# Graph attention, linear attention and sliced attention over 6,250 nodes

A Trainium2 kernel in raw Bass, and a series of changes to it. Each change is traced through the code, then its result is given.

The printed parts of the kernel first give each of 100,000 edges a rank among the edges of its tile of `R` = 125 nodes, then run the graph layer and two attention stages. For ranking, four column chunks from `CHUNKS` are each walked over `T` = 50 tiles in groups of `H` = 5. The vector engine writes a tile's mask, scan and product into slots of `masks`, `scanned` and `pick`. The tensor engine adds each `pick` slot into a PSUM bank, and the scalar engine copies the last scan column into `first` for the next chunk. The semaphores `masked`, `scanned_s`, `picked`, `added` and `carried` order these steps.

## The inputs

The reference program's inputs, by name, type and shape:

~~~text
x: float32 [6250, 256]
src: int32 [100000]
dst: int32 [100000]
L0_gnn_W_layer: float32 [256, 256]
L0_gnn_b_layer: float32 [256]
L0_gnn_w_a1: float32 [1, 256]
L0_gnn_b_a1: float32 [1]
L0_gnn_w_a2: float32 [1, 256]
L0_gnn_b_a2: float32 [1]
L0_mix_wq: float32 [256, 256]
L0_mix_bq: float32 [256]
L0_mix_wk: float32 [256, 256]
L0_mix_bk: float32 [256]
L0_mix_wv: float32 [256, 256]
L0_mix_bv: float32 [256]
L0_mix_wo: float32 [256, 256]
L0_mix_bo: float32 [256]
L0_ffn_W_fx: float32 [256, 512]
L0_ffn_b_fx: float32 [512]
L0_ffn_W_x: float32 [256, 512]
L0_ffn_b_x: float32 [512]
L0_ffn_W_slice: float32 [64, 64]
L0_ffn_b_slice: float32 [64]
L0_ffn_W_q: float32 [64, 64]
L0_ffn_W_k: float32 [64, 64]
L0_ffn_W_v: float32 [64, 64]
L0_ffn_W_out: float32 [512, 256]
L0_ffn_b_out: float32 [256]
L0_ffn_temperature: float32 [1, 8, 1, 1]
~~~

## The kernel

This version passes the check below. Parts that the changes do not touch are left out, as marked.

~~~python
from contextlib import ExitStack
import concourse.bass as bass
from concourse import mybir
F32 = mybir.dt.float32
I32 = mybir.dt.int32
BF16 = mybir.dt.bfloat16
U8 = mybir.dt.uint8
ALU = mybir.AluOpType
ACT = mybir.ActivationFunctionType
AX = mybir.AxisListType.X
N = 6250
D = 256
E = 100000
R = 125
T = N // R
DC = D // 128
EP = 125
EJ = E // EP
TW = D + 2
Q = 17
CH = Q * 128
ITEMS = T + E // CH + 1
U = 3
TAIL = T % U or U
ITEMS += (TAIL - ITEMS) % U
MIN_ROUNDS, MAX_ROUNDS = (T - TAIL) // U, (ITEMS - TAIL) // U
NOBODY = 200
CHUNKS = (0, 80, 240, 480, EJ)
CW = max(hi - lo for lo, hi in zip(CHUNKS, CHUNKS[1:]))
H = 5
TA = 26
SB = 40
HEADS = 8
HD = D // HEADS
FH = 8
G = 64
INNER = FH * G
IC = INNER // 128
EPS = 1e-5
LN_EPS = 1e-5
NORM_EPS = 1e-6
SLICE_SCALE = G ** -0.5
class Arena:
    def __init__(self, tensor, start, end):
        self.tensor, self.at, self.end = tensor, start, end
    def take(self, partitions, *shape, dtype=F32):
        n = 1
        for s in shape:
            n *= s
        words = n if dtype in (F32, I32) else (n + 1) // 2 if dtype == BF16 else (n + 3) // 4
        assert self.at + words <= self.end, (self.at, words, self.end)
        ap = self.tensor[0:partitions, self.at:self.at + words]
        self.at += words
        if dtype != F32:
            ap = ap.bitcast(dtype)
        if len(shape) == 2:
            ap = ap.rearrange("p (a b) -> p a b", a=shape[0])
        if len(shape) == 3:
            ap = ap.rearrange("p (a b c) -> p a b c", a=shape[0], b=shape[1])
        return ap
def bass_gps(nc, x, src, dst, gnn_W, gnn_b, gnn_wa1, gnn_ba1, gnn_wa2, gnn_ba2,
# ... lines 62 to 64 left out
    with ctx:
        def sem(name):
            return ctx.enter_context(nc.semaphore(name))
        def row(v):
            return v.rearrange("(a d) -> a d", a=1)
        bank = [ctx.enter_context(nc.psum_tensor(f"bank{i}", [128, 512], F32)) for i in range(8)]
        X = ctx.enter_context(nc.sbuf_tensor("X", [R, T, D], F32))
        BIG_W = T * INNER
        REST_W = 14400
        big = ctx.enter_context(nc.sbuf_tensor("big", [128, BIG_W], F32))
        rest = ctx.enter_context(nc.sbuf_tensor("rest", [128, REST_W], F32))
        table = nc.dram_tensor("node_table", [N, TW], F32, kind="Internal").ap()
        slots = nc.dram_tensor("edge_slots", [(ITEMS) * CH, 2], I32, kind="Internal").ap()
# ... lines 78 to 84 left out
        is_same = keep.take(R, ITEMS)
        rounds = keep.take(1, 1, dtype=I32)
        WT = keep.take(128, DC, D)
        gb_row = keep.take(1, D)
        a2min = keep.take(128, 1)
        rest_at = keep.at
        with ExitStack() as _:
            a = Arena(rest, rest_at, REST_W)
            payload = a.take(EP, EJ, 2, dtype=I32)
            place = a.take(EP, EJ, dtype=I32)
            before = a.take(128, 128)
            iota_i = a.take(128, 128, dtype=I32)
            counts = a.take(EP, T)
            signs = a.take(EP, TA + 1)
            below = a.take(EP, TA)
            first = a.take(EP, T)
            total = a.take(EP, T)
            chunks = a.take(EP, T)
            begun = a.take(EP, T)
            chunks_i = a.take(EP, T, dtype=I32)
            item_row = a.take(EP, ITEMS)
            in_use = a.take(1, MAX_ROUNDS)
            scal = a.take(1, 4)
            iota2 = a.take(128, ITEMS)
            iota2_i = a.take(128, ITEMS, dtype=I32)
            zero_row = a.take(1, 512)
            masks = a.take(EP, H, CW, dtype=U8)
            pick = a.take(EP, H, CW)
            b = Arena(big, 0, T * D)
            is_tile = b.take(EP, 2, EJ, dtype=U8)
            side = b.take(EP, 2, EJ, dtype=BF16)
            srci = b.take(EP, EJ, dtype=I32)
            dsti = b.take(EP, EJ, dtype=I32)
            srcf = b.take(EP, EJ)
            tile_i = b.take(EP, EJ, dtype=I32)
            tile_f = b.take(EP, EJ)
            scanned = b.take(EP, H, CW)
            one_row = b.take(EP, EJ)
            cmp = b.take(EP, ITEMS, T)
            empty = b.take(128, Q, 2, dtype=I32)
            edges_in, x_in, slots_empty = sem("edges_in"), sem("x_in"), sem("slots_empty")
            pool_made, empty_made = sem("pool_made"), sem("empty_made")
            rk = sem("rank_step")
            counted, prefixed, flags = sem("counted"), sem("prefixed"), sem("flags")
            to_count, signed = sem("to_count"), sem("signed")
            masked, scanned_s, picked, added = sem("masked"), sem("scanned"), sem("picked"), sem("added")
            carried, chunk_psum, place_ready = sem("carried"), sem("chunk_psum"), sem("place_ready")
            same_head = a.take(128, 128)
            slot_buf = a.take(EP, 2, SB, dtype=I32)
            edge_buf = a.take(EP, 2, SB, 2, dtype=I32)
            stats = a.take(R, T, 6)
            mean, var, rstd, shift = a.take(R, T), a.take(R, T), a.take(R, T), a.take(R, T)
            xn = a.take(R, 2, TW)
            xnT = a.take(128, 2, DC, R)
            kb, km, ks = a.take(R, D), a.take(R, D), a.take(R, D)
# ... lines 140 to 143 left out
            QT = b.take(128, DC, N)
            wq, wk, wv, wo = (b.take(128, DC, D) for _ in range(4))
            W = b.take(128, DC, D)
# ... lines 147 to 156 left out
            M = b.take(128, DC, D)
            B = b.take(128, DC, 128)
# ... lines 159 to 169 left out
            with nc.Block() as block:
                @block.sync
                def _(sp):
# ... lines 173 to 179 left out
                    for lo, hi in ((0, 112), (112, R)):
                        sp.dma_start(X[lo:hi], xv[lo:hi]).then_inc(x_in, 16)
                    def chunked(w):
                        return w.rearrange("(c p) n -> p c n", p=128)
                    def column(v):
                        return v.rearrange("(c p) -> p c", p=128)
# ... lines 186 to 195 left out
                    with sp.Fori(0, T // 2) as k:
                        for u in range(2):
                            t = 2 * k + u
                            sp.wait_ge(av_done, 2 * t + 2)
                            sp.dma_start(table[bass.ds(t * R, R), :], xn[:, u]).then_inc(table_out[u], 16)
                    for u in range(2):
                        sp.wait_ge(table_out[u], 16 * (T // 2))
                @block.gpsimd
                def _(pool):
                    pool.iota(iota_i, [[1, 128]], base=0, channel_multiplier=0).then_inc(pool_made, 1)
                    pool.iota(iota2_i, [[1, ITEMS]], base=0, channel_multiplier=0).then_inc(pool_made, 1)
                    pool.memset(ident, 0.0).then_inc(pool_made, 1)
                    pool.memset(before, 1.0).then_inc(pool_made, 1)
                    pool.memset(ones, 1.0).then_inc(pool_made, 1)
# ... lines 210 to 223 left out
                    with pool.Fori(0, EJ // (2 * SB)) as k:
                        for u in range(2):
                            at = (2 * k + u) * SB
                            pool.wait_ge(place_ready, k + 1)
                            pool.wait_ge(scattered[u], 16 * SB * k)
                            pool.tensor_copy(slot_buf[:, u], place[:, bass.ds(at, SB)]).then_inc(copied[u], 1)
                            pool.tensor_copy(edge_buf[:, u], payload[:, bass.ds(at, SB), :]).then_inc(copied[u], 1)
                            pool.wait_ge(copied[u], 2)
                            pool.sem_clear(copied[u])
                            for j in range(SB):
                                pool.indirect_dma_start(
                                    slots, bass.IndirectOffsetOnAxis(ap=slot_buf[:, u, j:j + 1], axis=0),
                                    edge_buf[:, u, j, :], None).then_inc(scattered[u], 16)
                    for u in range(2):
                        pool.wait_ge(scattered[u], 16 * EJ // 2)
                @block.tensor
                def _(pe):
                    pe.wait_ge(pool_made, 7)
                    pe.wait_ge(counted, 3 + T - TA)
                    pe.matmul(bank[0][0:EP, 0:T], before[0:EP, 0:EP], counts, start=True, stop=True)
                    pe.matmul(bank[1][0:EP, 0:T], ones[0:EP, 0:EP], counts, start=True, stop=True).then_inc(prefixed, 1)
                    pe.wait_ge(mix_made, 2)
                    for c, (lo, hi) in enumerate(zip(CHUNKS, CHUNKS[1:])):
                        w = hi - lo
                        sums = bank[4 + c % 2][0:EP, 0:w]
                        if c >= 2:
                            pe.wait_ge(place_ready, CHUNKS[c - 1] // (2 * SB))
                        pe.matmul(sums, zero_row[:, 0:EP], zero_row[:, 0:w], start=True, stop=False,
                                  skip_group_check=True)
                        with pe.Fori(0, T // H) as k:
                            for h in range(H):
                                pe.wait_ge(picked, c * T + H * k + (h + 1))
                                pe.matmul(sums, ident[0:EP, 0:EP], pick[:, h, 0:w], start=False, stop=False,
                                          skip_group_check=True).then_inc(added, 1)
                        pe.matmul(sums, zero_row[:, 0:EP], zero_row[:, 0:w], start=False, stop=True,
                                  skip_group_check=True).then_inc(chunk_psum, 1)
                    pe.wait_ge(weights_in, 16 * 15)
                    for c in range(DC):
                        for o in range(DC):
                            pe.matmul(bank[0][:, 2 * c:2 * c + 2], W[:, o, c * 128:(c + 1) * 128], wa[:, o, :],
                                      start=o == 0, stop=o == DC - 1)
                    for o in range(DC):
                        mm = pe.matmul(bank[0][:, 8:10], gb[:, o:o + 1].to_broadcast([128, 128]), wa[:, o, :],
                                       start=o == 0, stop=o == DC - 1)
                    mm.then_inc(va_psum, 1)
                    for o in range(DC):
                        for c in range(DC):
                            mm = pe.transpose(bank[1][:, (c * DC + o) * 128:(c * DC + o + 1) * 128],
                                              W[:, o, c * 128:(c + 1) * 128], ident)
                    mm.then_inc(va_psum, 1)
                    pe.wait_ge(mix_made, 2)
                    for c in range(DC):
                        pe.matmul(bank[6 + c][:, 0:D + 1], zero_row[:, 0:128], zero_row[:, 0:D + 1], start=True,
                                  stop=False, skip_group_check=True)
                    pe.wait_ge(va_done, 3)
                    def turn(t, u):
                        pe.wait_ge(xn_done, t + 1)
                        for c in range(DC):
                            mm = pe.transpose(bank[0][:, c * R:(c + 1) * R], xn[:, u, c * 128:(c + 1) * 128],
                                              ident[0:R, 0:R])
                        mm.then_inc(xnT_psum, 1)
                    def project(t, u, ahead):
# ... lines 286 to 341 left out
                    def norms(t, u):
                        for c in range(DC):
                            mm = pe.matmul(bank[3 * u][:, c * R:(c + 1) * R], B[:, c, :], QT[:, c, bass.ds(t * R, R)],
                                           start=True, stop=True)
                        mm.then_inc(norm_psum, 1)
                    def mix(t):
                        pe.wait_ge(mixed, t)
                        pe.wait_ge(qn_done, t + 1)
                        for c in range(DC):
                            pe.matmul(bank[1][0:R, 0:D], qn[:, c, :], M[:, c, :], start=c == 0, stop=False)
                        pe.matmul(bank[1][0:R, 0:D], ones[0:1, 0:R], bo, start=False, stop=True).then_inc(mix_psum, 1)
                    norms(0, 0)
                    with pe.Fori(0, T // 2 - 1) as k:
                        for u in range(2):
                            t = 2 * k + u
# ... lines 357 to 361 left out
                    mix(T - 2)
                    mix(T - 1)
                    pe.wait_ge(head_done, 10)
                    pe.transpose(bank[2][0:1, 0:R], mins[0:R, 0:1], ident[0:R, 0:R]).then_inc(head_psum, 1)
                    pe.wait_ge(head_done, 11)
                    pe.matmul(bank[3][:, 0:1], ones[0:1, :], mins[0:1, 1:2], start=True, stop=True).then_inc(head_psum, 1)
                @block.scalar
                def _(act):
                    act.wait_ge(to_count, 2)
                    act.copy(side[:, 0, 0:1], below[:, 0:1]).then_inc(signed, 1)
                    act.copy(side[:, 1, 0:1], below[:, 0:1]).then_inc(signed, 1)
                    with act.Fori(0, TA // 2) as k:
                        for half in range(2):
                            t = 2 * k + half
                            act.wait_ge(signed, t + 1)
                            act.activation(side[:, half, :], tile_f, ACT.Sign, bias=below[:, bass.ds(t, 1)],
                                           accum_out=signs[:, bass.ds(t + 1, 1)]).then_inc(signed, 1)
                    for c, (lo, hi) in enumerate(zip(CHUNKS[:-1], CHUNKS[1:-1])):
                        with act.Fori(0, T // H) as k:
                            for h in range(H):
                                t = H * k + h
                                act.wait_ge(scanned_s, c * T + t + 1)
                                act.copy(first[:, bass.ds(t, 1)], scanned[:, h, hi - lo - 1:hi - lo]).then_inc(carried, 1)
                    act.wait_ge(stats_done, 1)
                    act.activation(rstd, var, ACT.Sqrt).then_inc(std_done, 1)
                    def turned(t, u):
                        act.wait_ge(xnT_psum, t + 1)
                        act.copy(xnT[:, u].rearrange("p c r -> p (c r)"), bank[0][:, 0:DC * R]).then_inc(xnT_done, 1)
                    def k_and_q(t, u, ahead):
                        if ahead:
                            act.wait_ge(q_psum, t)
                            turned(t + 1, 1 - u)
                        act.wait_ge(km_done, t + 1)
                        act.activation(km, km, ACT.Exp).then_inc(ke_done, 1)
                        act.wait_ge(q_done, t)
                        act.wait_ge(qm_done, 2 * t + 2)
                        for c in range(DC):
                            act.activation(qr[:, c, :], bank[3][:, c * R:(c + 1) * R], ACT.Relu,
                                           bias=bq[:, c:c + 1]).then_inc(qe_done, 1)
                        act.activation(qm.rearrange("p c r -> p (c r)"), qm.rearrange("p c r -> p (c r)"),
                                       ACT.Exp).then_inc(qe_done, 1)
                    turned(0, 0)
                    with act.Fori(0, T // 2 - 1) as k:
                        for u in range(2):
                            k_and_q(2 * k + u, u, True)
# ... lines 407 to 409 left out
                def _(dve):
                    n = [0]
                    def step(ins):
                        n[0] += 1
                        ins.then_inc(rk, 1)
                        dve.wait_ge(rk, n[0])
                    dve.wait_ge(pool_made, 5)
                    step(dve.tensor_copy(iota_r, iota_i))
                    step(dve.tensor_copy(iota2, iota2_i))
                    dve.memset(one_row, 1.0).then_inc(counted, 2)
                    dve.wait_ge(edges_in, 32)
                    step(dve.tensor_copy(srcf, srci))
# ... lines 422 to 425 left out
                    dve.memset(signs[:, 0:1], float(EJ)).then_inc(to_count, 1)
                    dve.tensor_scalar(below, iota_r[0:EP, 0:TA], -1.0, -0.5, ALU.mult, ALU.add).then_inc(to_count, 1)
                    with dve.Fori(0, (T - TA) // 2) as k:
                        for half in range(2):
                            t = 2 * k + half
                            dve.wait_ge(counted, t + 1)
                            dve.tensor_scalar(is_tile[:, half, :], tile_f, iota_r[0:EP, bass.ds(t + TA, 1)], 0.0,
                                              ALU.is_equal, ALU.add, accum_out=counts[:, bass.ds(t + TA, 1)]
                                              ).then_inc(counted, 1)
                    dve.wait_ge(signed, TA + 2)
                    step(dve.tensor_tensor(counts[:, 0:TA], signs[:, 0:TA], signs[:, 1:TA + 1], ALU.subtract))
                    dve.tensor_scalar(counts[:, 0:TA], counts[:, 0:TA], 0.5, None, ALU.mult).then_inc(counted, 1)
                    dve.wait_ge(prefixed, 1)
                    step(dve.tensor_copy(first, bank[0][0:EP, 0:T]))
                    step(dve.tensor_copy(total, bank[1][0:EP, 0:T]))
                    step(dve.tensor_scalar(chunks_i, total, 1.0 / CH, 0.5 - 0.5 / CH, ALU.mult, ALU.add))
                    step(dve.tensor_copy(chunks, chunks_i))
                    step(dve.tensor_scalar(chunks, chunks, 1.0, None, ALU.max))
                    step(dve.tensor_tensor_scan(begun, one_row[:, 0:T], chunks, 0.0, ALU.mult, ALU.add))
                    step(dve.tensor_tensor(total, begun, chunks, ALU.subtract))
                    step(dve.tensor_scalar(total, total, float(CH), -1.0, ALU.mult, ALU.add))
                    step(dve.tensor_tensor(first, first, total, ALU.add))
                    dve.memset(pick, 0.0).then_inc(added, H)
                    for c, (lo, hi) in enumerate(zip(CHUNKS, CHUNKS[1:])):
                        w = hi - lo
                        tiles = tile_f[:, lo:hi]
                        if c:
                            dve.wait_ge(carried, c * T)
                        with dve.Fori(0, T // H) as k:
                            g = c * T + H * k
                            dve.wait_ge(picked, g)
                            for h in range(H):
                                dve.tensor_scalar(masks[:, h, 0:w], tiles, iota_r[0:EP, bass.ds(H * k + h, 1)], None,
                                                  ALU.is_equal).then_inc(masked, 1)
                            if hi < EJ:
                                dve.wait_ge(carried, g)
                            for h in range(H):
                                dve.wait_ge(masked, g + (h + 1))
                                dve.tensor_tensor_scan(scanned[:, h, 0:w], one_row[:, 0:w], masks[:, h, 0:w],
                                                       first[:, bass.ds(H * k + h, 1)], ALU.mult,
                                                       ALU.add).then_inc(scanned_s, 1)
                            for h in range(H):
                                dve.wait_ge(scanned_s, g + (h + 1))
                                dve.wait_ge(added, g + (h + 1))
                                dve.tensor_tensor(pick[:, h, 0:w], masks[:, h, 0:w], scanned[:, h, 0:w],
                                                  ALU.mult).then_inc(picked, 1)
                        dve.wait_ge(chunk_psum, c + 1)
                        dve.tensor_copy(place[:, lo:hi], bank[4 + c % 2][0:EP, 0:w]
                                        ).then_inc(place_ready, w // (2 * SB))
                    step(dve.tensor_tensor(cmp, begun.unsqueeze(1).to_broadcast([EP, ITEMS, T]),
                                           iota2[0:EP].unsqueeze(2).to_broadcast([EP, ITEMS, T]), ALU.is_le))
                    step(dve.tensor_reduce(item_row, cmp, AX, ALU.add))
                    dve.memset(is_same[:, 0:1], 0.0).then_inc(flags, 1)
                    dve.memset(is_last[:, 0:1], 0.0).then_inc(flags, 1)
                    dve.memset(item_tile[:, 0:1], 0).then_inc(flags, 1)
                    dve.tensor_tensor(is_same[:, 1:ITEMS], item_row[:, 1:ITEMS], item_row[:, 0:ITEMS - 1],
                                      ALU.is_equal).then_inc(flags, 1)
                    dve.tensor_tensor(is_last[:, 1:ITEMS], item_row[:, 0:ITEMS - 1], item_row[:, 1:ITEMS],
                                      ALU.is_lt).then_inc(flags, 1)
                    dve.tensor_scalar(is_last[:, ITEMS:ITEMS + 1], item_row[:, ITEMS - 1:ITEMS], float(T), None,
                                      ALU.is_lt).then_inc(flags, 1)
                    dve.tensor_scalar(item_tile[:, 1:ITEMS + 1], item_row[0:1], float(T - 1), None,
                                      ALU.min).then_inc(flags, 1)
                    step(dve.tensor_scalar(in_use, iota2[0:1, 0:MAX_ROUNDS], float(U), float(TAIL), ALU.mult, ALU.add))
                    step(dve.tensor_scalar(in_use, in_use, begun[0:1, T - 1:T], None, ALU.is_lt))
                    step(dve.tensor_reduce(scal[:, 0:1], in_use, AX, ALU.add))
                    step(dve.tensor_copy(rounds, scal[:, 0:1]))
                    dve.wait_ge(flags, 7)
                    dve.wait_ge(x_in, 32)
                    with dve.Fori(0, T) as t:
                        dve.bn_stats(stats[:, t, :], X[:, t, :]).then_inc(ra, 1)
                    dve.wait_ge(ra, T)
# ... lines 498 to 518 left out
                    def normalise(t, u):
                        dve.tensor_scalar(xn[:, u, 0:D], X[:, t, :], rstd[:, bass.ds(t, 1)], shift[:, bass.ds(t, 1)],
                                          ALU.mult, ALU.add).then_inc(xn_done, 1)
                    def k_and_q(t, u):
# ... lines 523 to 528 left out
                        dve.wait_ge(kb_done, t + 1)
                        dve.tensor_scalar(km, kb, 0.0, None, ALU.min).then_inc(km_done, 1)
                        dve.wait_ge(q_psum, t + 1)
                        dve.wait_ge(q_done, t)
# ... lines 533 to 537 left out
                        dve.wait_ge(qe_done, 3 * t + 3)
                        dve.tensor_tensor(QT[:, :, bass.ds(t * R, R)], qr, qm, ALU.add).then_inc(q_done, 1)
                    normalise(0, 0)
                    with dve.Fori(0, T // 2 - 1) as k:
# ... lines 542 to 564 left out
                    for c in range(DC):
                        dve.tensor_scalar(B[:, c, :], same_head, kx[:, c, D:D + 1], None, ALU.mult).then_inc(head_done, 1)
                    dve.wait_ge(head_psum, 4)
                    dve.tensor_copy(M.rearrange("p c n -> p (c n)"), bank[3][:, :]).then_inc(head_done, 1)
# ... lines 569 to 575 left out
                    def divide(t):
                        dve.wait_ge(norm_inv, t + 1)
                        dve.tensor_tensor(qn, QT[:, :, bass.ds(t * R, R)], qr, ALU.mult).then_inc(qn_done, 1)
                    def add(t):
                        dve.wait_ge(mix_psum, t + 1)
                        dve.tensor_tensor(X[:, t, :], X[:, t, :], bank[1][0:R, 0:D], ALU.add).then_inc(mixed, 1)
# ... lines 582 to 596 left out
                    dve.wait_ge(head_psum, 6)
                    dve.tensor_scalar(a2min, bank[3][:, 0:1], -1.0, None, ALU.add).then_inc(head_done, 1)
        a = Arena(rest, rest_at, REST_W)
        stats2 = a.take(R, T, 6)
        WL = a.take(128, DC, INNER)
        bL = a.take(R, INNER)
        after_stats = a.at
        with ExitStack() as _:
            b = Arena(big, 0, BIG_W)
            Gt = b.take(128, U, Q * TW)
            V = b.take(128, U, Q, R)
# ... lines 608 to 622 left out
            AGG = a.take(R, D + 1)
            An, AnT, flagT = a.take(R, D + 1), a.take(128, DC, R), a.take(1, R)
            sinv = a.take(R, 1)
            GROUPS = [range(g, min(g + 4, Q)) for g in range(0, Q, 4)]
            NG = len(GROUPS)
            PARTS = [range(8), range(8, Q)]
# ... lines 629 to 639 left out
            SM, SZ, SA = 13, 4, 3
            with nc.Block() as block:
# ... lines 642 to 652 left out
                    def load(i, u):
                        sp.wait_ge(s_score, 3 * i)
                        sp.dma_start(item[:, u, :], view[bass.ds(i, 1)].rearrange("c p f -> (c p) f")
                                     ).then_inc(item_in[u], 16)
# ... lines 657 to 662 left out
                def _(pool):
                    more = pool.value_load(rounds, min_val=MIN_ROUNDS, max_val=MAX_ROUNDS)
                    def gather(k, u):
                        for part, (freed, gathered) in enumerate(((half_used, half_gathered), (used, rest_gathered))):
                            pool.wait_ge(freed[u], k + 1)
                            pool.wait_ge(marked, 2 * (U * k + u) + part)
                            pool.tensor_tensor(mark, iota_r[0:1, 0:1], iota_r[0:1, 0:1], ALU.add).then_inc(marked, 1)
                            if part == 0:
                                pool.wait_ge(item_in[u], 16)
# ... lines 672 to 683 left out
                def _(pe):
# ... lines 685 to 703 left out
                    def upper(ap):
                        return ap.bitcast(BF16).rearrange("p (r w) -> p r w", w=2)[:, :, 1]
# ... lines 706 to 714 left out
                    def turn_largest(i):
                        pe.wait_ge(s_most, i + 1)
                        pe.transpose(bank[bMost][0:R, 0:128], most, ident).then_inc(s_mostT, 1)
                    def spread(i):
                        pe.wait_ge(s_turned, NG * i + 2 * NG)
# ... lines 720 to 725 left out
                    def into_x(i):
                        pe.wait_ge(s_an, SA * i + SA)
                        pe.wait_ge(s_anTc, 2 * i)
                        for c in range(DC):
                            pe.transpose(bank[bAnT][:, c * R:(c + 1) * R], An[:, c * 128:(c + 1) * 128], ident[0:R, 0:R])
                        pe.transpose(bank[bAnT][0:1, 256:256 + R], An[:, D:D + 1], ident[0:R, 0:R]).then_inc(s_anT, 1)
                    def out_x(i):
                        pe.wait_ge(s_anTc, 2 * i + 2)
                        pe.wait_ge(s_x, i)
                        for c in range(DC):
                            pe.matmul(bank[bOut][0:R, 0:D], AnT[:, c, :], WT[:, c, :], start=c == 0, stop=False)
                        pe.matmul(bank[bOut][0:R, 0:D], flagT, gb_row, start=False, stop=True).then_inc(s_out, 1)
                    def sum_edges(i, u, groups):
                        for qs in groups:
# ... lines 740 to 747 left out
                    def step(i, u, ahead):
                        spread(i)
                        if ahead:
                            turn(i + 1, (u + 1) % U)
                        into_x(i)
                        out_x(i)
                        if ahead:
                            turn_largest(i + 1)
                        sum_edges(i, u, GROUPS)
# ... lines 757 to 767 left out
                def _(act):
                    more = act.value_load(rounds, min_val=MIN_ROUNDS, max_val=MAX_ROUNDS)
                    def turned(i):
                        act.wait_ge(s_cm, i)
                        for g, qs in enumerate(GROUPS):
                            w = 128 * len(qs)
                            act.wait_ge(v_turned, NG * i + (g + 1))
                            act.activation(own_T[:, g * 512:g * 512 + w], bank[bT[g % 3]][0:R, 0:256].bitcast(BF16)[:, 0:w],
                                           ACT.Sign).then_inc(s_turned, 1)
                    def turn_sums(i):
                        act.wait_ge(s_anT, i + 1)
                        act.wait_ge(s_out, i)
                        act.copy(AnT.rearrange("p c r -> p (c r)"), bank[bAnT][:, 0:DC * R]).then_inc(s_anTc, 1)
                        act.copy(flagT, bank[bAnT][0:1, 256:256 + R]).then_inc(s_anTc, 1)
                    def step(i, u, ahead):
                        act.wait_ge(s_small, SM * i + SM)
                        act.activation(fade, mo, ACT.Exp).then_inc(s_fade, 1)
                        if ahead:
                            turned(i + 1)
                        turn_sums(i)
                        act.wait_ge(s_z, SZ * i + SZ)
                        act.activation(weight, z, ACT.Exp).then_inc(s_exp, 1)
# ... lines 790 to 797 left out
                def _(dve):
# ... lines 799 to 808 left out
                    dve.memset(AGG, 0.0).then_inc(s_fin, 1)
                    dve.tensor_copy(ident16, ident).then_inc(s_set, 1)
                    dve.memset(new, 0.0).then_inc(s_turned, NG)
                    dve.tensor_scalar(base, A12[:, :, 0], a2min[0:R], None, ALU.add).then_inc(s_fin, 1)
                    dve.wait_ge(s_fin, 2)
                    dve.wait_ge(fw_in, 80)
# ... lines 815 to 823 left out
                    def heads(p):
                        return temp[0:p].unsqueeze(2).to_broadcast([p, FH, G])
                    def split(ap):
                        return ap.rearrange("p (h g) -> p h g", h=FH)
# ... lines 828 to 834 left out
                    def add_sums(i, done, count):
# ... lines 836 to 838 left out
                        dve.wait_ge(s_an, SA * i + 1)
                        dve.tensor_scalar(sinv, AGG[:, D:D + 1], 1e-30, None, ALU.max).then_inc(s_agg, 1)
                        dve.wait_ge(s_agg, i + 1)
                        dve.reciprocal(sinv, sinv).then_inc(s_an, 1)
                        dve.wait_ge(s_an, SA * i + 2)
                        dve.wait_ge(s_anT, i)
                        dve.tensor_scalar(An, AGG, sinv, None, ALU.mult).then_inc(s_an, 1)
                    def add_x(i):
                        tile = dve.value_load(item_tile[0:1, bass.ds(i, 1)], min_val=0, max_val=T - 1)
# ... lines 848 to 852 left out
                    def build(i, u, k):
                        rows = Gt[:, u, :].rearrange("p (q w) -> p q w", q=Q)
                        for part, gathered in enumerate((half_gathered, rest_gathered)):
                            lo, hi = PARTS[part][0], PARTS[part][-1] + 1
                            dve.wait_ge(gathered[u], 16 * (hi - lo) * (k + 1))
                            dve.tensor_scalar(score[:, u, lo:hi], rows[:, lo:hi, D + 1], a2min, None,
                                              ALU.subtract).then_inc(s_score, 1)
# ... lines 860 to 866 left out
                    def largest(i, u):
                        dve.wait_ge(s_v, Q * i + Q)
                        dve.wait_ge(s_mostT, i)
                        dve.tensor_reduce(most, V[:, u].rearrange("p q r -> p r q"), AX, ALU.max).then_inc(s_most, 1)
                    def maxima(i):
                        def small(j, ins):
                            ins.then_inc(s_small, 1)
                            dve.wait_ge(s_small, SM * i + j)
# ... lines 875 to 883 left out
                        small(5, dve.tensor_tensor(zn, own, new, ALU.add))
                        dve.tensor_scalar(cm[:, 0:1], own, 0.0, None, ALU.add).then_inc(s_small, 1)
                        dve.scalar_tensor_tensor(mo, zo, 0.01, zo, ALU.mult, ALU.max).then_inc(s_small, 1)
                        small(8, dve.scalar_tensor_tensor(cm[:, 1:2], zn, 0.01, zn, ALU.mult, ALU.max))
# ... lines 888 to 892 left out
                    def exponents(i, u):
# ... lines 894 to 902 left out
                        dve.wait_ge(s_z, SZ * i + 3)
                        dve.tensor_scalar(z, z, 0.0, None, ALU.min).then_inc(s_z, 1)
                    def weigh(i, u):
                        dve.wait_ge(s_exp, i + 1)
                        for q in range(Q):
                            dve.tensor_scalar(V[:, u, q, :], iota_r[:, 0:R], local[:, u, q:q + 1], weight[:, q:q + 1],
                                              ALU.is_equal, ALU.mult).then_inc(s_w, 1)
                    def step(i, u, k, ahead):
                        maxima(i)
                        if ahead:
                            build(i + 1, (u + 1) % U, k + 1 if u == U - 1 else k)
                        add_sums(i, used[(u - 1) % U], k + 1 if u == 0 else k + 2)
                        exponents(i, u)
                        if ahead:
                            largest(i + 1, (u + 1) % U)
                        dve.wait_ge(s_fade, i + 1)
                        dve.tensor_tensor(keepf, fade, is_same[:, bass.ds(i, 1)], ALU.mult).then_inc(s_fin, 1)
                        weigh(i, u)
                        add_x(i)
# ... lines 922 to 934 left out
        FB, FU = 4, 8
        SW = big[0:R, 0:T * INNER].rearrange("p (t n) -> p t n", t=T)
        with ExitStack() as _:
            var = a.take(R, T)
            y, yT = a.take(R, FU, D + 1), a.take(128, 2, DC, R)
            L = a.take(R, FB, INNER)
# ... lines 941 to 948 left out
            with nc.Block() as block:
                @block.tensor
                def _(pe):
# ... lines 952 to 955 left out
                    def turn(t, u):
                        pe.wait_ge(y_done, t + 1)
                        for c in range(DC):
                            mm = pe.transpose(bank[3 * (u % 2)][:, c * R:(c + 1) * R], y[:, u, c * 128:(c + 1) * 128],
                                              ident[0:R, 0:R])
                        mm.then_inc(yT_psum, 1)
                    def logits(t, u):
                        pe.wait_ge(yT_done, t + 1)
                        for c in range(DC):
                            mm = pe.matmul(bank[1 + u % 2][0:R, :], yT[:, u % 2, c, :], WL[:, c, :], start=c == 0,
                                           stop=c == DC - 1)
                        mm.then_inc(l_psum, 1)
                    def sums(t, u):
                        pe.wait_ge(sw_done, t + 2)
                        for c in range(IC):
                            mm = pe.matmul(bank[4 + c][:, 0:D + 1], L[:, u % FB, c * 128:(c + 1) * 128], y[:, u, :],
                                           start=False, stop=False, skip_group_check=True)
                        mm.then_inc(sum_psum, 1)
                    def step(t, u, ahead):
                        if ahead:
                            pe.wait_ge(yT_done, t + 1)
                            turn(t + 2, (u + 2) % FU)
                        sums(t - 1, (u - 1) % FU)
                        if ahead:
                            pe.wait_ge(l_done, t + 1)
                            logits(t + 2, (u + 2) % FU)
# ... lines 982 to 999 left out
                    def turned(t, u):
                        act.wait_ge(yT_psum, t + 1)
                        act.copy(yT[:, u % 2].rearrange("p c r -> p (c r)"), bank[3 * (u % 2)][:, 0:DC * R]
                                 ).then_inc(yT_done, 1)
                    def exp(t, u):
                        act.wait_ge(l_sub, t + 1)
                        act.activation(L[:, u], L[:, u], ACT.Exp).then_inc(l_exp, 1)
# ... lines 1007 to 1021 left out
                    def keep_sw(t, u):
                        pool.wait_ge(sw_done, t + 2)
                        pool.tensor_copy(SW[:, t, :], L[:, u]).then_inc(sw_kept, 1)
# ... lines 1025 to 1032 left out
                    def step(ins):
                        n[0] += 1
                        ins.then_inc(fs, 1)
                        dve.wait_ge(fs, n[0])
# ... lines 1037 to 1053 left out
                    def split(ap):
                        return ap.rearrange("p (h g) -> p h g", h=FH)
# ... lines 1056 to 1059 left out
                    def normalise(t, u):
                        dve.tensor_scalar(y[:, u, 0:D], X[:, t, :], rstd[:, bass.ds(t, 1)], shift[:, bass.ds(t, 1)],
                                          ALU.mult, ALU.add).then_inc(y_done, 1)
                    def biased(t, u):
                        dve.wait_ge(l_psum, t + 1)
                        dve.tensor_tensor(L[:, u], bank[1 + u % 2][0:R, :], bL, ALU.add).then_inc(l_done, 1)
                    def maxima(t, u):
                        dve.wait_ge(l_done, t + 1)
                        dve.tensor_reduce(top[:, u % 2], split(L[:, u]), AX, ALU.max).then_inc(l_top, 1)
                    def below(t, u):
                        dve.wait_ge(l_top, t + 1)
                        dve.tensor_tensor(split(L[:, u]), split(L[:, u]),
                                          top[:, u % 2].unsqueeze(2).to_broadcast([R, FH, G]),
                                          ALU.subtract).then_inc(l_sub, 1)
                    def totals(t, u):
                        dve.wait_ge(l_exp, t + 1)
                        dve.tensor_reduce(tot[:, u % 2], split(L[:, u]), AX, ALU.add).then_inc(l_tot, 1)
                    def inverse(t, u):
                        dve.wait_ge(l_tot, t + 1)
                        dve.reciprocal(inv[:, u % 2], tot[:, u % 2]).then_inc(l_inv, 1)
                    def divide(t, u):
                        dve.wait_ge(l_inv, t + 1)
                        dve.tensor_tensor(split(L[:, u]), split(L[:, u]),
                                          inv[:, u % 2].unsqueeze(2).to_broadcast([R, FH, G]),
                                          ALU.mult).then_inc(sw_done, 1)
# ... lines 1085 to 1110 left out
        with ExitStack() as _:
# ... lines 1112 to 1120 left out
            P, PT = a.take(G, INNER), sT
# ... lines 1122 to 1125 left out
            with nc.Block() as block:
                @block.sync
                def _(sp):
                    for to, of in ((Wfx, W_fx.rearrange("(c p) n -> p c n", p=128)), (bfx, row(b_fx)), (Wq, W_q), (Wk, W_k),
                                   (Wv, W_v), (Wo, W_out.rearrange("(h c) d -> c h d", h=FH))):
                        sp.dma_start(to, of).then_inc(aw_in, 16)
                def head(h, of=None):
                    return slice(h * G, (h + 1) * G)
                @block.tensor
# ... lines 1135 to 1173 left out
                def _(act):
                    act.wait_ge(ad, 12)
                    act.activation(P, P, ACT.Exp, scale=SLICE_SCALE).then_inc(ae, 1)
# ... lines 1177 to 1179 left out
                    def step(ins):
                        n[0] += 1
                        ins.then_inc(ad, 1)
                        dve.wait_ge(ad, n[0])
                    def split(ap_):
                        return ap_.rearrange("p (h g) -> p h g", h=FH)
# ... lines 1186 to 1222 left out
        with ExitStack() as _:
# ... lines 1224 to 1231 left out
            with nc.Block() as block:
                @block.sync
                def _(sp):
                    sp.dma_start(bout, row(b_out).to_broadcast([R, D])).then_inc(bo_in, 16)
                    with sp.Fori(0, T // 2) as k:
                        for u in range(2):
                            t = 2 * k + u
                            sp.wait_ge(o_done, t + 1)
                            sp.dma_start(out[bass.ds(t * R, R), :], res[:, u]).then_inc(o_out[u], 16)
                    for u in range(2):
                        sp.wait_ge(o_out[u], 16 * (T // 2))
# ... lines 1243 to 1279 left out
                def _(act):
                    def turned(t, u):
                        act.wait_ge(swT_psum, t + 1)
                        act.copy(swT[:, u].rearrange("p c r -> p (c r)"), bank[u][:, 0:IC * R]).then_inc(swT_done, 1)
                    for t in range(2):
                        turned(t, t)
# ... lines 1286 to 1301 left out
_INS = ["x", "src", "dst", "L0_gnn_W_layer", "L0_gnn_b_layer", "L0_gnn_w_a1", "L0_gnn_b_a1", "L0_gnn_w_a2",
# ... lines 1303 to 1305 left out
def kernel(**inputs):
# ... lines 1307 to 1312 left out
    for name in _INS:
        a = _np.ascontiguousarray(inputs[name])
        arrays[f"in_{name}_dram"] = a
        args.append(nc.dram_tensor(f"in_{name}_dram", a.shape, _mybir.dt.from_np(a.dtype), kind="ExternalInput").ap())
    result = nc.dram_tensor("out_dram", (N, D), F32, kind="ExternalOutput").ap()
# ... lines 1318 to 1321 left out
~~~

## The check

Each version is built for the chip and then run in the instruction-level simulator with its race detector on. The run must end, and the outputs must be finite and agree with the reference within bounds. A version can fail by a data race (a PSUM bank conflict among them), a semaphore race, a deadlock, NaN or inf, wrong values, a read of memory that it has not written, or a refusal by the build. The simulator fills memory that was never written with NaN and refuses most reads of bytes that still belong to an earlier tile.

## Change 1, to the kernel above

~~~diff
--- before.py
+++ after.py
@@ -451,23 +451,23 @@
                         tiles = tile_f[:, lo:hi]
                         if c:
                             dve.wait_ge(carried, c * T)
-                        with dve.Fori(0, T // H) as k:
-                            g = c * T + H * k
+                        with dve.Fori(0, T // 2) as k:
+                            g = c * T + 2 * k
                             dve.wait_ge(picked, g)
-                            for h in range(H):
-                                dve.tensor_scalar(masks[:, h, 0:w], tiles, iota_r[0:EP, bass.ds(H * k + h, 1)], None,
+                            for half in range(2):
+                                dve.tensor_scalar(masks[:, half, 0:w], tiles, iota_r[0:EP, bass.ds(2 * k + half, 1)], None,
                                                   ALU.is_equal).then_inc(masked, 1)
                             if hi < EJ:
                                 dve.wait_ge(carried, g)
-                            for h in range(H):
-                                dve.wait_ge(masked, g + (h + 1))
-                                dve.tensor_tensor_scan(scanned[:, h, 0:w], one_row[:, 0:w], masks[:, h, 0:w],
-                                                       first[:, bass.ds(H * k + h, 1)], ALU.mult,
+                            for half in range(2):
+                                dve.wait_ge(masked, g + (half + 1))
+                                dve.tensor_tensor_scan(scanned[:, half, 0:w], one_row[:, 0:w], masks[:, half, 0:w],
+                                                       first[:, bass.ds(2 * k + half, 1)], ALU.mult,
                                                        ALU.add).then_inc(scanned_s, 1)
-                            for h in range(H):
-                                dve.wait_ge(scanned_s, g + (h + 1))
-                                dve.wait_ge(added, g + (h + 1))
-                                dve.tensor_tensor(pick[:, h, 0:w], masks[:, h, 0:w], scanned[:, h, 0:w],
+                            for half in range(2):
+                                dve.wait_ge(scanned_s, g + (half + 1))
+                                dve.wait_ge(added, g + (half + 1))
+                                dve.tensor_tensor(pick[:, half, 0:w], masks[:, half, 0:w], scanned[:, half, 0:w],
                                                   ALU.mult).then_inc(picked, 1)
                         dve.wait_ge(chunk_psum, c + 1)
                         dve.tensor_copy(place[:, lo:hi], bank[4 + c % 2][0:EP, 0:w]
~~~

The change makes the vector engine's rank loop take tiles in pairs, using slots 0 and 1 of `masks`, `scanned` and `pick`, while the tensor and scalar loops keep groups of `H`. Two things are to be checked: whether the `pick` slot that each tensor matmul reads holds that tile's product, and whether the `scanned` slot that `act.copy` reads holds the scan of the tile it carries.

The tensor loop still reads `pick[:, h, 0:w]` with `h` running to 4, so it takes tile 2 from slot 2. The vector engine now puts tile 2's product in slot 0. Slot 2 holds zeros from `dve.memset(pick, 0.0)`, so it is written memory, but the product is lost. The memset also gives `added` 5, so tile 2's wait for 3 passes whether or not matmul 0 has read slot 0. That overwrite is unordered.

`scanned` lies in `big` with five slots, and every scan now targets `scanned[:, half, 0:w]`, slot 0 or 1. In chunk 0 the copies of tiles 0 and 1 read slots 0 and 1 correctly and raise `carried` to 2, which admits the second trip's scans. Tile 2's scan fills slot 0 and makes `scanned_s` 3. That admits `act.copy` for `t` = 2, which reads column 79 of slot 2, where no scan has written.

The unordered `pick` write sits behind tile 3's scan in the vector queue, which the Trainium skill's PSUM page calls strict FIFO. The copy needs no more than tile 2's scan, so although no wait orders the two, it is the one to expect first, and the run stops on unwritten memory in `big`.

Verdict: it reads memory that it has not written, or goes out of bounds.

Result: the version read memory that it had not written, or went out of bounds.

~~~text
RuntimeError: Attempt to read data for sbuf tensor big (id: 7) accessed memory that's uninitialized
~~~

## Change 2, to the kernel above

~~~diff
--- before.py
+++ after.py
@@ -377,11 +377,11 @@
                             act.activation(side[:, half, :], tile_f, ACT.Sign, bias=below[:, bass.ds(t, 1)],
                                            accum_out=signs[:, bass.ds(t + 1, 1)]).then_inc(signed, 1)
                     for c, (lo, hi) in enumerate(zip(CHUNKS[:-1], CHUNKS[1:-1])):
-                        with act.Fori(0, T // H) as k:
-                            for h in range(H):
-                                t = H * k + h
+                        with act.Fori(0, T // 2) as k:
+                            for half in range(2):
+                                t = 2 * k + half
                                 act.wait_ge(scanned_s, c * T + t + 1)
-                                act.copy(first[:, bass.ds(t, 1)], scanned[:, h, hi - lo - 1:hi - lo]).then_inc(carried, 1)
+                                act.copy(first[:, bass.ds(t, 1)], scanned[:, half, hi - lo - 1:hi - lo]).then_inc(carried, 1)
                     act.wait_ge(stats_done, 1)
                     act.activation(rstd, var, ACT.Sqrt).then_inc(std_done, 1)
                     def turned(t, u):
~~~

The change makes the scalar engine's carry loop walk the tiles in pairs and read `scanned` by `half`, while the vector loop still works in groups of `H`. Two things are to be checked: whether `scanned[:, half]` holds tile `t`'s scan when `scanned_s` admits the copy into `first`, and whether the `carried` increments still match every count that the vector engine waits for.

The vector loop scans tile `t` into slot `t` mod 5 and adds one to `scanned_s` for each scan. Before each group's scans, in every chunk but the last, it waits for `carried` to reach `g`, a multiple of 5. The scalar loop now reads slot `t` mod 2. Tiles 0 and 1 agree. For tiles 2, 3 and 4 the copies read slots 0, 1 and 0, which still hold tiles 0, 1 and 0, so `first` receives wrong carries. These copies are still ordered against the scans, so they are wrong values and not yet a race.

After five copies `carried` is 5 and the second group's scans start: tile 5 is scanned into slot 0 and tile 6 into slot 1. The copy for `t` = 5 has `half` = 1. It waits for `scanned_s` at 6, which tile 5's scan supplies, and then reads column 79 of slot 1. Tile 6's scan, the seventh increment, is writing that slot, and no wait orders the two. This is a data race on `scanned` in `big`.

The counts themselves hold: 25 trips of two give 50 increments of `carried` a chunk, enough for `c * T` and every `g`.

Verdict: it fails with a data race.

Result: the version failed with a data race.

~~~text
RaceCondition: Single-core race (core 0)
READ(big) without proper synchronization with prior op WRITE(big) which is DVE instruction #68, but this READ is only synchronized with DVE instructions through #67.
Prior Instruction I-1113 : DVE TensorScalarPtr out=[dt.float32@big_set+5520:[[25600, 125], [1, 80]]] in=[dt.float32@big_set+6800:[[25600, 125], [1, 80]], dt.float32@rest_set:R[DVE_tmp_1118][[14400, 125], [1, 1]], dt.uint8@rest_set+21924:[[57600, 125], [1, 80]]] op0=AluOpType.mult reverse0=False op1=AluOpType.add reverse1=False apply_transpose=False is_tensor_scalar_addr=False is_scalar_tensor_tensor=True is_tensor_tensor_scan=True negate_second_output=False  update:S[scanned]++1
[cut]
~~~

## Change 3, to the kernel above

~~~diff
--- before.py
+++ after.py
@@ -445,7 +445,7 @@
                     step(dve.tensor_tensor(total, begun, chunks, ALU.subtract))
                     step(dve.tensor_scalar(total, total, float(CH), -1.0, ALU.mult, ALU.add))
                     step(dve.tensor_tensor(first, first, total, ALU.add))
-                    dve.memset(pick, 0.0).then_inc(added, H)
+                    dve.memset(pick, 0.0).then_inc(added, 2)
                     for c, (lo, hi) in enumerate(zip(CHUNKS, CHUNKS[1:])):
                         w = hi - lo
                         tiles = tile_f[:, lo:hi]
~~~

The change lowers the increment that the memset of `pick` gives to `added` from `H` to 2, leaving the groups of `H` tiles as they are. Two things are to be checked: whether every vector wait on `added` within a group can be met by matmuls that the tensor engine is already free to run, and whether each `pick` slot has been read before it is overwritten.

Number the tiles n = `c * T + t`. The vector engine waits for `added` at n + 1 before writing tile n's product. With a seed of 2 that asks for n − 1 matmuls, through tile n − 2. Matmul n − 2 waits for `picked` at n − 1, which products 0 to n − 2 supply, and all of these precede the waiting product in the vector stream. At a chunk's start the tensor engine also waits on `place_ready`: 1 for chunk 2 and 3 for chunk 3. The copies of chunk 0 and of chunks 0 and 1 supply these. So the first stall, at tile 2, needs matmul 0, whose product is earlier in the vector stream. The kernel above already needs that matmul for tile 5's product, so the wait on `mix_made` in front of it is not new.

There are five `pick` slots and `T` = 50 is a multiple of 5, so slot n mod 5 was last read by matmul n − 5. The wait covers every matmul through n − 2, which includes it. Each increment is attached to its matmul, and the Trainium skill's TensorE page states that matmuls complete in program order. The first five writes follow the memset, because the wait at 1 needs its increment. The smaller seed only makes the vector engine run less far ahead.

Verdict: it passes the check.

Result: the version passed the check.
